# A change to a kernel

A Trainium2 kernel in Tile for eight cores. Each change is traced through the code before it is run; then its result is given, and at the end why.

## The inputs

From the reference program:

~~~python
kernel_name = 'mk_adj_resnorm_d1_adj_r2_2c1de7'
_drawn_inputs = setup_float32
def setup_float32(seed: int=0):
    np.random.seed(seed)
    _w = jnp.asarray
    def _rec_inputs():
        import jax
        import jax.numpy as jnp
        _gk = jax.random.key(0)
        x = -0.000929 + 1 * jax.random.normal(jax.random.fold_in(_gk, 1), (8192, 128), jnp.float32)
        _a = jax.random.bernoulli(jax.random.fold_in(_gk, 2), 0.000244141, (8192, 8192))
        _a = jnp.logical_or(_a, jnp.eye(8192, dtype=bool))
        _af = _a.astype(jnp.float32)
        _af = _af * jax.random.uniform(jax.random.fold_in(_gk, 3), (8192, 8192), jnp.float32, 0.05, 1)
        adj = _af
        return (x, adj)
    x, adj = _rec_inputs()
    def _L0_gnn_setup():
        import jax, jax.numpy as jnp
        import numpy as np
        N = 4096
        F_IN = 128
        F_OUT = 128
        key = jax.random.key(0)
        k1, k2, k3, k4 = jax.random.split(key, 4)
        x = jax.random.normal(k1, (N, F_IN), dtype=jnp.float32)
        adjacency = jax.random.uniform(k2, (N, N), dtype=jnp.float32)
        W = jax.random.normal(k3, (F_OUT, F_IN), dtype=jnp.float32) * (1.0 / np.sqrt(F_IN))
        b = jax.random.normal(k4, (F_OUT,), dtype=jnp.float32) * 0.01
        return {'x': x, 'adjacency': adjacency, 'W': W, 'b': b}
    _L0_gnn_all = _L0_gnn_setup()
    _L0_gnn_in = {k: v for k, v in _L0_gnn_all.items() if k in ('W', 'b')}
    del _L0_gnn_all
    return {'x': x, 'adj': adj, 'L0_gnn_W': _L0_gnn_in['W'], 'L0_gnn_b': _L0_gnn_in['b']}
def setup_float32(seed=0):
    import zlib
    import numpy as np
    out = dict(_drawn_inputs(seed))
    spreads = {}
    factors = {'L0_gnn_b': 6.437}
    for name, (base, spread) in spreads.items():
        noise = np.random.default_rng([zlib.crc32(name.encode()), seed]).standard_normal(out[name].shape)
        drawn = base * np.exp(spread * noise) if base else spread * noise
        out[name] = jnp.asarray(drawn.astype(out[name].dtype))
    for name, factor in factors.items():
        out[name] = (out[name] * factor).astype(out[name].dtype)
    return out
def setup_inputs():
    return {k: jnp.asarray(v).astype(jnp.bfloat16) for k, v in setup_float32(0).items()}
~~~

## The kernel

This version passes the check below.

~~~python
import concourse.bass as bass
from concourse import mybir
from concourse.masks import make_identity
F32 = mybir.dt.float32
BF = mybir.dt.bfloat16
ALU = mybir.AluOpType
ACTF = mybir.ActivationFunctionType
ET = mybir.EngineType
AX = mybir.AxisListType.X
def input_shard_spec():
    return {"adj": (("core_a", "core_b", "hbm"), None)}
def kernel(tc, ins, outs):
    nc = tc.nc
    adj, x, w, b = ins["adj"], ins["x"], ins["L0_gnn_W"], ins["L0_gnn_b"]
    out = outs[0]
    GROUPS = [list(range(8))]
    NT = 8
    DVE_ROWS = {1: (), 2: (1,), 3: (1,), 4: (1,), 5: (1,), 6: (1,), 7: (1, 3)}
    with tc.sbuf_pool(name="const", bufs=1) as const, tc.sbuf_pool(
        name="big", bufs=1
    ) as big, tc.tile_pool(name="ps", bufs=1, space=bass.MemoryType.PSUM) as ps, tc.manual_schedule(
        engines={ET.PE, ET.DVE, ET.Activation, ET.Pool}
    ):
        xn = big.tile([128, 32, 2, 128], BF, name="xn", tag="at7")
        wn = const.tile([128, 128], BF, name="wn")
        nc.scalar.dma_start(out=wn[:], in_=w[:, :])
        bt = const.tile([128, 128], BF, name="bt")
        nc.scalar.dma_start(out=bt[:], in_=b[None, :].to_broadcast([128, 128]))
        pid = nc.scalar.partition_id()
        xo = const.tile([128, 8, 128], BF, name="xo")
        nc.scalar.dma_start(
            out=xo[:].rearrange("p (u b) f -> p u b f", u=4),
            in_=x[bass.ds(pid * 1024, 1024), :].rearrange("(u p b) f -> p u b f", u=4, b=2),
        )
        av = adj[:, :].rearrange("(u h i r b) (g c) -> u b h g r i c", u=4, h=2, i=2, b=2, g=4)
        xv = x[:, :].rearrange("(R v k c b) f -> v R c k (b f)", R=8, v=2, k=16, b=2)
        for v in range(2):
            for R in range(8):
                nc.sync.dma_start(
                    out=xn[R * 16 : (R + 1) * 16, v * 16 : (v + 1) * 16].rearrange("c k b f -> c k (b f)"),
                    in_=xv[v, R],
                )
        nat = {}
        for t in range(NT):
            for h in range(2):
                an = big.tile([128, 2, 2048], BF, name=f"an{t}_{h}", tag="nat", bufs=4)
                for g in range(4):
                    nc.sync.dma_start(out=an[g * 32 : (g + 1) * 32], in_=av[t // 2, t % 2, h, g])
                nat[t, h] = an
        idf = const.tile([128, 128], F32, name="idf")
        make_identity(nc, idf[:])
        idb = const.tile([128, 128], BF, name="idb")
        nc.vector.tensor_copy(idb[:], idf[:])
        sel = const.tile([128, 4, 32], F32, name="sel")
        nc.vector.tensor_copy(sel[:, 0, :], idf[:, 0:32])
        for g in range(1, 4):
            nc.vector.tensor_tensor(
                out=sel[:, 0, :], in0=sel[:, 0, :], in1=idf[:, g * 32 : (g + 1) * 32], op=ALU.add
            )
        for i in range(1, 4):
            nc.vector.tensor_copy(sel[:, i, :], sel[:, 0, :])
        imask = const.tile([128, 4], F32, name="imask")
        nc.vector.tensor_reduce(out=imask[:], in_=idf[:].rearrange("p (i r) -> p i r", r=32), axis=AX, op=ALU.add)
        onec = const.tile([128, 1], BF, name="onec")
        nc.vector.memset(onec[:], 1.0)
        epsc = const.tile([128, 1], F32, name="epsc")
        nc.vector.memset(epsc[:], 1e-5)
        warm = const.tile([128, 1], F32, name="warm")
        nc.scalar.activation(out=warm[:], in_=epsc[:], func=ACTF.Abs_reciprocal_sqrt)
        S = big.tile([128, 32, 2, 128], BF, name="S")
        Sv = S[:].rearrange("p k b f -> p (k b) f")
        xnv = xn[:].rearrange("p k b f -> p (k b) f")
        So = const.tile([128, 8, 128], F32, name="So")
        AT = [big.tile([128, 32, 128], F32, name=f"at{t}", tag=f"at{t}") for t in range(NT)]
        atb = [a[:].bitcast(BF).rearrange("p k (i b) -> p k i b", b=2) for a in AT]
        recv = [const.tile([128, 8], F32, name=f"recv{t}") for t in range(NT)]
        sq = [const.tile([16, 8], F32, name=f"sq{t}") for t in range(NT)]
        part = [const.tile([128, 4], F32, name=f"part{t}") for t in range(NT)]
        deg1 = const.tile([128, 8], F32, name="deg1")
        dinvc = const.tile([128, 8], F32, name="dinvc")
        junkA = const.tile([128, 2048], BF, name="junkA")
        junkD = const.tile([128, 1024], BF, name="junkD")
        wT = const.tile([128, 128], BF, name="wT")
        Y = {}
        def y_bank(h):
            Y[h] = ps.tile([128, 2, 128], F32, name=f"Yt{h}", tag=f"Y{h}", padded_shape=[128, 4, 128])
        def s_stage(blocks, between):
            tps, xts = {}, {}
            N = len(blocks)
            def head(n):
                if n < N:
                    tps[n] = ps.tile([128, 8, 128], BF, name="tp", tag=f"Y{n % 2}")
                    for q in range(8):
                        nc.tensor.transpose(tps[n][:, q, :], blocks[n][0][:, q, :], idb[:])
            def evac(n):
                if n < N:
                    xts[n] = const.tile([128, 8, 128], BF, name="xt", bufs=2)
                    nc.scalar.copy(
                        xts[n][:].rearrange("p a f -> p (a f)").bitcast(F32),
                        tps[n][:].rearrange("p a f -> p (a f)").bitcast(F32),
                    )
            head(0)
            head(1)
            evac(0)
            for n, (_, dst) in enumerate(blocks):
                evac(n + 1)
                for h in range(2):
                    sp = ps.tile([128, 4, 128], F32, name="sp", tag=("Y2", "st0", "Y3", "st1")[2 * (n % 2) + h])
                    for q in range(4):
                        nc.tensor.matmul(
                            sp[:, q, :], lhsT=xts[n][:, h * 4 + q, :], rhs=wT[:],
                            start=q == 0, stop=q == 3, skip_group_check=True,
                        )
                    bias = bt[:].unsqueeze(1).to_broadcast([128, 4, 128])
                    if h:
                        nc.vector.tensor_tensor(out=dst[:, 4:8], in0=sp[:], in1=bias, op=ALU.add)
                    else:
                        st = const.tile([128, 4, 128], F32, name="st", bufs=2)
                        nc.scalar.copy(st[:], sp[:])
                        nc.gpsimd.tensor_tensor(out=dst[:, 0:4], in0=st[:], in1=bias, op=ALU.add)
                head(n + 2)
                if n in between:
                    between[n]()
        first = [True] * 4
        def main(t, s, last=False):
            u, bb = s // 2, s % 2
            for n in range(8):
                nc.tensor.matmul(
                    Y[t // 2][:, t % 2, :], lhsT=atb[t][:, 8 * u + n, :, bb], rhs=S[:, 8 * u + n, bb, :],
                    start=first[t // 2], stop=last and n == 7, skip_group_check=True,
                )
                first[t // 2] = False
        def transposes(t, h, which=3):
            for i in (2 * h, 2 * h + 1):
                if not which & (1 << i % 2):
                    continue
                src = nat[t, h][:].bitcast(F32)[:, i % 2, :]
                nc.vector.transpose(
                    AT[t][:, :, i * 32 : (i + 1) * 32].rearrange("p k (a c) -> p k a c", a=2),
                    src.rearrange("p (a k c) -> p k a c", a=2, c=16),
                )
        def rowsums(t, h):
            if t == 0:
                return
            a = nat[t, h]
            for i in (2 * h, 2 * h + 1):
                acc = part[t][:, i : i + 1]
                if i in DVE_ROWS[t]:
                    nc.vector.scalar_tensor_tensor(
                        out=junkD[:], in0=a[:, i % 2, 0:1024], scalar=1.0, in1=a[:, i % 2, 1024:2048],
                        op0=ALU.mult, op1=ALU.add, accum_out=acc,
                    )
                else:
                    nc.scalar.activation(out=junkA[:], in_=a[:, i % 2, :], func=ACTF.Copy, accum_out=acc)
        def rs_pe(t):
            rc = ps.tile([128, 1], F32, name="rc", tag="sm", bufs=2)
            for k in range(64):
                nc.tensor.matmul(
                    rc[:], lhsT=atb[t][:, k // 2, :, k % 2], rhs=onec[:], start=k == 0, stop=k == 63
                )
            dc = const.tile([128, 1], F32, name="dc")
            nc.scalar.copy(dc[:], rc[:])
            nc.scalar.activation(out=part[t][:], in_=imask[:], func=ACTF.Copy, scale=dc[:])
        def exchange(t):
            rp = ps.tile([16, 4, 2], F32, name="rp", tag="sm", bufs=2)
            for hh in range(2):
                nc.tensor.matmul(
                    rp[:, :, hh], lhsT=sel[:, 0, hh * 16 : hh * 16 + 16], rhs=part[t][:], start=True, stop=True
                )
            nc.scalar.activation(out=sq[t][:], in_=rp[:].rearrange("p a b -> p (a b)"), func=ACTF.Abs_reciprocal_sqrt, bias=1.0)
            cc.remote_dma_broadcast_einops(
                recv[t][:], sq[t][:], remote_sem=cc.sems[t], repeat="R p f -> S (R p) f"
            )
            cc.wait_inc(cc.sems[t], 16, acquire=[recv[t][:]])
        def own_deg(t):
            cp = ps.tile([128, 4], F32, name="cp", tag="sm", bufs=2)
            nc.tensor.matmul(cp[:], lhsT=sel[:].rearrange("p i r -> p (i r)"), rhs=part[t][:], start=True, stop=True)
            junk4 = const.tile([128, 4], F32, name="junk4", bufs=2)
            nc.vector.scalar_tensor_tensor(
                out=junk4[:], in0=cp[:], scalar=1.0, in1=imask[:], op0=ALU.add, op1=ALU.mult,
                accum_out=deg1[:, t : t + 1],
            )
        def own_scale(lo, hi):
            nc.scalar.activation(out=dinvc[:, lo:hi], in_=deg1[:, lo:hi], func=ACTF.Abs_reciprocal_sqrt)
        def own_term(t):
            for _ in range(2):
                nc.gpsimd.tensor_tensor(
                    out=So[:, t, :], in0=So[:, t, :], in1=dinvc[:, t : t + 1].to_broadcast([128, 128]), op=ALU.mult
                )
            nc.gpsimd.tensor_tensor(out=So[:, t, :], in0=So[:, t, :], in1=xo[:, t, :], op=ALU.add)
        def scale(s):
            u, bb = s // 2, s % 2
            if s < NT - 1:
                for k in (0, 4):
                    sl = S[:, 8 * u + k : 8 * u + k + 4, bb, :]
                    nc.gpsimd.tensor_tensor(
                        out=sl, in0=sl, in1=recv[s][:, k : k + 4].unsqueeze(2).to_broadcast([128, 4, 128]),
                        op=ALU.mult,
                    )
            else:
                for k in range(8):
                    sl = S[:, 8 * u + k, bb, :]
                    nc.vector.tensor_scalar(
                        out=sl, in0=sl, scalar1=recv[s][:, k : k + 1], scalar2=None, op0=ALU.mult
                    )
        with tc.collective(replica_groups=GROUPS, shared_outs=[r[:] for r in recv], sems=NT) as cc:
            tp = ps.tile([128, 8, 128], BF, name="tp", tag="Y0")
            nc.tensor.transpose(tp[:, 0, :], wn[:], idb[:])
            nc.vector.tensor_copy(wT[:], tp[:, 0, :])
            blocks = [(xnv[:, n * 8 : n * 8 + 8], Sv[:, n * 8 : n * 8 + 8]) for n in range(8)]
            s_stage(
                blocks + [(xo[:], So[:])],
                {5: lambda: transposes(0, 0, 1), 6: lambda: transposes(0, 0, 2)},
            )
            for h in range(4):
                y_bank(h)
            transposes(0, 1)
            rs_pe(0)
            exchange(0)
            for t in range(NT):
                units = [(i, t - 1) for i in range(t)] + [(t, s) for s in range(t)]
                scale(t)
                if t < NT - 1:
                    rowsums(t + 1, 0)
                    transposes(t + 1, 0)
                own_deg(t)
                if t in (3, 6):
                    own_scale(t - 3 + t // 6, t + 1)
                if t >= 4:
                    own_term(t - 4)
                if t < NT - 1:
                    rowsums(t + 1, 1)
                    transposes(t + 1, 1)
                cut = len(units) - min(3, len(units))
                for un in units[:cut]:
                    main(*un)
                if t < NT - 1:
                    exchange(t + 1)
                for un in units[cut:]:
                    main(*un)
            own_scale(7, 8)
            for t in range(4, 8):
                own_term(t)
        ga = [big.tile([128, 8, 512], BF, name=f"ga{h}", tag="nat", bufs=4) for h in range(2)]
        ov = out[:, :].rearrange("(R u p b) f -> p R u (b f)", R=8, u=4, b=2)
        sums = const.tile([128, 8], F32, name="sums")
        nmean = const.tile([128, 8], F32, name="nmean")
        ssq = const.tile([128, 8], F32, name="ssq")
        rstd = const.tile([128, 8], F32, name="rstd")
        yo = const.tile([128, 8, 128], BF, name="yo")
        junkE = const.tile([128, 128], F32, name="junkE")
        with tc.collective(replica_groups=GROUPS, shared_outs=[g[:] for g in ga], sems=4) as cc2:
            for u in range(4):
                q = slice(2 * u, 2 * u + 2)
                for t in (2 * u, 2 * u + 1):
                    main(t, NT - 1, last=True)
                for t in (2 * u, 2 * u + 1):
                    nc.vector.scalar_tensor_tensor(
                        out=So[:, t, :], in0=Y[u][:, t % 2, :], scalar=dinvc[:, t : t + 1], in1=So[:, t, :],
                        op0=ALU.mult, op1=ALU.add, accum_out=sums[:, t : t + 1],
                    )
                nc.vector.tensor_scalar(
                    out=nmean[:, q], in0=sums[:, q], scalar1=-1.0 / 128, scalar2=None, op0=ALU.mult
                )
                for t in (2 * u, 2 * u + 1):
                    nc.scalar.activation(
                        out=junkE[:], in_=So[:, t, :], func=ACTF.Square, bias=nmean[:, t : t + 1],
                        accum_out=ssq[:, t : t + 1],
                    )
                nc.scalar.activation(
                    out=rstd[:, q], in_=ssq[:, q], func=ACTF.Abs_reciprocal_sqrt, scale=1.0 / 128, bias=epsc[:]
                )
                for t in (2 * u, 2 * u + 1):
                    nc.vector.tensor_scalar(
                        out=yo[:, t, :], in0=So[:, t, :], scalar1=nmean[:, t : t + 1], scalar2=rstd[:, t : t + 1],
                        op0=ALU.add, op1=ALU.mult,
                    )
                dst = ga[u // 2][:].rearrange("p R (v q) -> p R v q", v=2)[:, :, u % 2, :]
                cc2.remote_dma_broadcast_einops(
                    dst, yo[:, q, :].rearrange("p t f -> p (t f)"), remote_sem=cc2.sems[u], repeat="R p f -> S p R f"
                )
                cc2.wait_inc(cc2.sems[u], 16, acquire=[dst])
                nc.sync.dma_start(out=ov[:, :, u, :], in_=dst)
~~~

## The check

Each version is built for the chip and then run in the instruction-level simulator with its race detector on. The run must end, and the outputs must be finite and agree with the reference within bounds. A version can fail by a data race, a semaphore race, a deadlock, NaN or inf, wrong values, a read of memory that it has not written, or a refusal by the build. The simulator fills memory that was never written with NaN and refuses most reads of bytes that still belong to an earlier tile. Tile gives a tile its slot at its first write; tiles of one tag take their slots in the order in which the code first writes them, while other ready work may be reordered; a deadlock over slots is found when the kernel is built. The race detector takes semaphore waits and drains, with what follows from them, as order. Queue order serves between TensorE's matmuls and transposes, except in the row-tile case below; on another engine it does not order a compute instruction's write after an earlier compute instruction's read, whatever the distance. It also counts as data races, when nothing orders them, two engines on one PSUM bank and 32-partition quadrant, reads included; two matmuls from different row tiles of one tiling mode into one bank and quadrant; and two Pool instructions in which different Q7 cores both read or both write the same 16 partitions, the cores being counted from each operand's start partition. A wait on an engine's compute instruction covers its earlier compute instructions. Most reads of SBUF or PSUM bytes last written under another tensor's name are refused, padding included.

## Change 1, to the kernel above

~~~diff
--- before.py
+++ after.py
@@ -15,7 +15,8 @@
     out = outs[0]
     GROUPS = [list(range(8))]
     NT = 8
-    DVE_ROWS = {1: (), 2: (1,), 3: (1,), 4: (1,), 5: (1,), 6: (1,), 7: (1, 3)}
+    NPE = 3
+    DVE_ROWS = {3: (1,), 4: (1,), 5: (1,), 6: (1,), 7: (1, 3)}
     with tc.sbuf_pool(name="const", bufs=1) as const, tc.sbuf_pool(
         name="big", bufs=1
     ) as big, tc.tile_pool(name="ps", bufs=1, space=bass.MemoryType.PSUM) as ps, tc.manual_schedule(
@@ -44,8 +45,9 @@
         for t in range(NT):
             for h in range(2):
                 an = big.tile([128, 2, 2048], BF, name=f"an{t}_{h}", tag="nat", bufs=4)
-                for g in range(4):
-                    nc.sync.dma_start(out=an[g * 32 : (g + 1) * 32], in_=av[t // 2, t % 2, h, g])
+                for i in range(2):
+                    for g in range(4):
+                        nc.sync.dma_start(out=an[g * 32 : (g + 1) * 32, i], in_=av[t // 2, t % 2, h, g][:, i])
                 nat[t, h] = an
         idf = const.tile([128, 128], F32, name="idf")
         make_identity(nc, idf[:])
@@ -140,7 +142,7 @@
                     src.rearrange("p (a k c) -> p k a c", a=2, c=16),
                 )
         def rowsums(t, h):
-            if t == 0:
+            if t < NPE:
                 return
             a = nat[t, h]
             for i in (2 * h, 2 * h + 1):
@@ -158,7 +160,7 @@
                 nc.tensor.matmul(
                     rc[:], lhsT=atb[t][:, k // 2, :, k % 2], rhs=onec[:], start=k == 0, stop=k == 63
                 )
-            dc = const.tile([128, 1], F32, name="dc")
+            dc = const.tile([128, 1], F32, name="dc", bufs=2)
             nc.scalar.copy(dc[:], rc[:])
             nc.scalar.activation(out=part[t][:], in_=imask[:], func=ACTF.Copy, scale=dc[:])
         def exchange(t):
@@ -198,11 +200,15 @@
                         op=ALU.mult,
                     )
             else:
-                for k in range(8):
+                for k in range(5):
                     sl = S[:, 8 * u + k, bb, :]
                     nc.vector.tensor_scalar(
                         out=sl, in0=sl, scalar1=recv[s][:, k : k + 1], scalar2=None, op0=ALU.mult
                     )
+                sl = S[:, 8 * u + 5 : 8 * u + 8, bb, :]
+                nc.gpsimd.tensor_tensor(
+                    out=sl, in0=sl, in1=recv[s][:, 5:8].unsqueeze(2).to_broadcast([128, 3, 128]), op=ALU.mult
+                )
         with tc.collective(replica_groups=GROUPS, shared_outs=[r[:] for r in recv], sems=NT) as cc:
             tp = ps.tile([128, 8, 128], BF, name="tp", tag="Y0")
             nc.tensor.transpose(tp[:, 0, :], wn[:], idb[:])
@@ -223,22 +229,26 @@
                 if t < NT - 1:
                     rowsums(t + 1, 0)
                     transposes(t + 1, 0)
-                own_deg(t)
-                if t in (3, 6):
-                    own_scale(t - 3 + t // 6, t + 1)
                 if t >= 4:
                     own_term(t - 4)
                 if t < NT - 1:
                     rowsums(t + 1, 1)
                     transposes(t + 1, 1)
+                if t:
+                    own_deg(t - 1)
+                if t == 4:
+                    own_scale(0, 4)
                 cut = len(units) - min(3, len(units))
                 for un in units[:cut]:
                     main(*un)
+                if t + 1 < NPE:
+                    rs_pe(t + 1)
                 if t < NT - 1:
                     exchange(t + 1)
                 for un in units[cut:]:
                     main(*un)
-            own_scale(7, 8)
+            own_deg(7)
+            own_scale(4, 8)
             for t in range(4, 8):
                 own_term(t)
         ga = [big.tile([128, 8, 512], BF, name=f"ga{h}", tag="nat", bufs=4) for h in range(2)]
~~~

### Trace

1. The diff in order.
- `NPE = 3`; `DVE_ROWS` loses keys 1 and 2.
- The adjacency load becomes eight DMAs per `an` tile, each `[32, 2048]`; tag `nat`, 4 slots.
- `rowsums` returns for t < 3, so `part[1]` and `part[2]` lose their old writer.
- `dc` gets `bufs=2`.
- `scale(7)`: blocks 0..4 stay on VectorE, blocks 5..7 move to GpSimd; this touches `S` and `recv[7]`.
- In the main loop, `own_deg(t)` and `own_scale` move: `own_deg(t - 1)` now comes after the second `transposes`, and `own_scale(0, 4)` stands at t == 4. This touches `deg1`, `dinvc` and PSUM tag `sm`.
- `rs_pe(t + 1)` is added for t = 0 and 1, before `exchange`; tag `sm`, `dc`, `part`.
- The tail becomes `own_deg(7)`, `own_scale(4, 8)`, then `own_term(4..7)`.

2. Loads. `av` has axes u b h g r i c. `av[t // 2, t % 2, h, g]` leaves r, i, c = 32, 2, 2048, and `[:, i]` leaves `[32, 2048]`. The target `an[g * 32 : (g + 1) * 32, i]` is also `[32, 2048]`. Two values of i times four of g cover all 128 partitions and both halves, so every byte of `an` is written. Partitions come from dim 0 only, which is the form the Trainium skill's SBUF page requires. Closed by the slice bounds.

3. Who writes `part[1]` and `part[2]`? At t = 0, `rs_pe(1)` runs before `exchange(1)` and ends with `out=part[t][:]`, all four columns. At t = 1, `rs_pe(2)` precedes `exchange(2)`. At t = 2, `t + 1 < NPE` is 3 < 3, false, and `rowsums(3, ·)` has already filled `part[3]`: h = 0 gives i = 0, 1 and h = 1 gives i = 2, 3. `DVE_ROWS[t]` is looked up only for t of 3 to 7, all still keys. No missing writer here.

4. Does `rs_pe(1)` read `atb[1]` complete? `transposes(1, 0)` and `transposes(1, 1)` stand earlier in the t = 0 body, and each writes two of the four i blocks of `AT[1]`. All 128 columns per k are present. Its value: the 64 matmuls against `onec` sum the 4096 adjacency columns; `scale=dc[:]` times `imask` spreads partition p's sum into column p // 32, and the others become 0. `sel` then folds partitions in `exchange`, exactly as for `part[0]`. Values agree with the form used for t = 0.

5. PSUM slots. Tags `Y0` to `Y3`, `st0`, `st1` and two `sm` slots make 8 banks, unchanged. The `sm` order at t = 0 is now rc(0), rp(0), rc(1), rp(1); at t = 1 it is cp(0), rc(2), rp(2). Each of these tiles is read by one `nc.scalar` or `nc.vector` instruction that stands next to its matmuls in program order, before the slot's next writer, so a release never depends on a later instruction. No slot cycle appears. `dc` grows by a single `[128, 1]` F32 slot, a negligible space change.

6. `scale(7)`: u = 3, bb = 1. VectorE covers k = 24..28, GpSimd covers `S[:, 29:32, 1, :]`, shape `[128, 3, 128]`; `recv[7][:, 5:8]` broadcast is `[128, 3, 128]`. All operands lie in SBUF, so GpSimd is allowed. The two engines write disjoint blocks, and the readers `main(t, 7, last=True)` read both through tracked tile accesses. Nothing overlaps.

7. Moved `own_deg`. At t = 1 it handles column 0, at t = 4 column 3, at t = 7 column 6, and the tail handles column 7. `part[t - 1]` is complete each time: `part[0]` from `rs_pe(0)`, `part[3]` from the rowsums issued at t = 2. Every column of `deg1` gets one writer. At the tail, `own_scale(4, 8)` follows `own_deg(4)` to `own_deg(7)`, so `deg1[:, 4:8]` is full there.

8. Moved `own_scale` against `own_term`: is `dinvc` written before its first reader? Previously `own_scale(0, 4)` ran at t = 3, and the first reader, `own_term(0)`, at t = 4. The new body at t = 4 reads in this order: `scale(4)`, `rowsums(5, 0)`, `transposes(5, 0)`, `own_term(0)`, `rowsums(5, 1)`, `transposes(5, 1)`, `own_deg(3)`, `own_scale(0, 4)`. `own_term(0)` thus executes `in1=dinvc[:, t : t + 1]` with t = 0 while `own_scale` has not been called at all.

9. Could anything else fill `dinvc[:, 0:1]` earlier? The only instruction with `dinvc` as output is the activation in `own_scale`, `out=dinvc[:, lo:hi]`. Its calls are now the one at `if t == 4` and the one in the tail. `dinvc` is allocated as `const.tile([128, 8], F32, name="dinvc")` and has no memset. The other readers are the remaining `own_term` calls and the last section's `scalar=dinvc[:, t : t + 1]`, none a writer.

10. Could dependency tracking put the write first? Dependencies follow the order in which the code traces accesses. The later write becomes a write after the read by `own_term(0)`, so `own_scale(0, 4)` is held behind that read rather than moved before it. GpSimd is also in the manually scheduled engine set. The read therefore meets bytes that no instruction has written, on every schedule.

11. Consequence: the tile has no first write yet when it is read. If the read were let through, it would return the simulator's NaN fill, and `So[:, 0, :]` times NaN would reach the output. For t = 5, 6, 7 the readers `own_term(1..3)` come after `own_scale(0, 4)` and are sound. Only the first trip breaks.

12. Forecast. The loads, row sums, PSUM slots and split scaling show no fault. The one certain fault is the swapped order at t = 4: `own_term(0)` reads `dinvc[:, 0:1]` before its only writer. It should be met first as a read of memory that was never written; NaN would be its downstream form.

Verdict before the run: it reads memory that it has not written, or goes out of bounds (chance of passing: 3 in 100).

### Result

The version read memory that it had not written, or went out of bounds.

~~~text
concourse.bass_interp.WorkerFailure: Worker process crashed during simulation: 1 (exit code 1), 2 (exit code 1), 3 (exit code 1), 4 (exit code 1), 5 (exit code 1)
Worker 1 raised RuntimeError: Attempt to read data for sbuf tensor dinvc_332 (id: 68) accessed memory that's uninitialized
(The other workers' errors are in this exception's `raised`, and on stderr.)
~~~

## Trying a fix

Steps 8 to 10 found this fault: the message's unwritten sbuf tensor `dinvc_332` (id: 68) is `dinvc`, read by `own_term(0)` at t = 4 before `own_scale(0, 4)`. Workers 1 to 5 are listed, and worker 1's error is printed. The repair places `own_term` after `own_scale`.

~~~diff
--- before.py
+++ after.py
@@ -230,6 +230,4 @@
                     rowsums(t + 1, 0)
                     transposes(t + 1, 0)
-                if t >= 4:
-                    own_term(t - 4)
                 if t < NT - 1:
                     rowsums(t + 1, 1)
@@ -239,4 +237,6 @@
                 if t == 4:
                     own_scale(0, 4)
+                if t >= 4:
+                    own_term(t - 4)
                 cut = len(units) - min(3, len(units))
                 for un in units[:cut]:
~~~

At t = 4, `own_deg(3)` completes `deg1[:, 0:4]`, `own_scale(0, 4)` writes four columns of `dinvc`, and only then does `own_term(0)` read one. Columns 4 to 7 are written in the tail before their readers. GpSimd waits a little later in its order, but the awaited work needs only earlier results, so no cycle arises. No tile is added. A fault hidden in the new `rs_pe` calls or the split `scale(7)` is the remaining risk, and a small one. Chance of passing: 90 in 100.

The patched version passed the check.

The pass confirms that with `own_term(0)` behind `own_scale(0, 4)` the fault is cured; the patched version was not run on a chip. No part of the change is given up. The forecast's "GpSimd waits a little later in its order" is false: the calls that `own_term` passed issue no GpSimd instruction, so its order is unchanged and only a wait for the scale is added. The `rs_pe` and `scale(7)` hunks were not tested alone.

## Why change 1 failed

The rule, from the check: most reads of bytes never written are refused, `own_term(0)`'s read of `dinvc` among them. Dependencies follow traced accesses, so a write traced after a read is held behind it instead of supplying it. In the original kernel `own_scale` for columns 0 to 3 ran at t == 3, one trip earlier. On a chip the fault would harm too: `So[:, 0, :]` would be multiplied twice by whatever the column held, and it feeds the output.

The trace in hindsight. Step 8 decided it, and step 9 closed it by finding no other writer. One number is false, in step 4: "sum the 4096 adjacency columns". The 64 matmuls contract 128 partitions each, 64 × 128 = 8192 columns, which agrees with g = 4 times c = 2048 in `av`. The finding does not rest on it. The failing run agrees with step 10 that nothing puts the write ahead of the read. The pass of the patched version shows that the row-sum, PSUM and split-scaling hunks met no fault in the check.

To carry over. When a change moves a writer of a tile later or a reader earlier, list the readers of that tile, and check for each that a write of the bytes it reads stands ahead of it in the order in which the code is traced: earlier in the same trip, in a trip before it, or before the loop.
